# A change to a kernel

A Trainium2 kernel in Tile for eight cores. Each change is traced through the code before it is run; then its result is given, and at the end why.

## The inputs

From the reference program:

~~~python
kernel_name = 'mk_decoder_postln_d1_seqx_r8_050713'
~~~

The reference program's inputs, by name, type and shape, before any split over the cores:

~~~text
x: bfloat16 [4, 512, 128]
ctx_1024: bfloat16 [4, 32, 128]
L0_attn_Wq: bfloat16 [128, 128]
L0_attn_Wk: bfloat16 [128, 128]
L0_attn_Wv: bfloat16 [128, 128]
L0_attn_Wo: bfloat16 [128, 128]
L0_attn_bo: bfloat16 [128]
L0_xattn_Wq: bfloat16 [128, 1024]
L0_xattn_bq: bfloat16 [1024]
L0_xattn_Wk: bfloat16 [128, 1024]
L0_xattn_bk: bfloat16 [1024]
L0_xattn_Wv: bfloat16 [128, 1024]
L0_xattn_bv: bfloat16 [1024]
L0_xattn_Wo: bfloat16 [1024, 128]
L0_xattn_bo: bfloat16 [128]
L0_ffn_router_w: bfloat16 [128, 8]
L0_ffn_gate_proj: bfloat16 [8, 128, 352]
L0_ffn_up_proj: bfloat16 [8, 128, 352]
L0_ffn_down_proj: bfloat16 [8, 352, 128]
~~~

## The kernel

This version passes the check below. Lines that stand in the diff are not repeated here, as marked.

~~~python
import numpy as np
import ml_dtypes
from concourse import mybir
import concourse.bass as bass
# ... lines 5 to 343 stand in the diff
            cc.remote_dma_broadcast_einops(every[:], y[:].rearrange("p j d -> p (j d)"), remote_sem=recv, repeat="R p f -> S p R f")
            cc.wait_inc(recv, 16, acquire=[every[:]])
        of = out[:, :, :].rearrange("b t d -> (b t) d").rearrange("(r p j) d -> p r (j d)", r=8, j=2)
        for i in range(4):
            eng = nc.sync if i % 2 == 0 else nc.scalar
            eng.dma_start(out=of[:, 2 * i:2 * i + 2, :], in_=every[:, 2 * i:2 * i + 2, :])
~~~

## The check

Each version is built for the chip and then run in the instruction-level simulator with its race detector on. The run must end, and the outputs must be finite and agree with the reference within bounds. A version can fail by a data race, a semaphore race, a deadlock, NaN or inf, wrong values, a read of memory that it has not written, or a refusal by the build. The simulator fills memory that was never written with NaN and refuses most reads of bytes that still belong to an earlier tile. Tile gives a tile its slot at its first write; tiles of one tag take their slots in the order in which the code first writes them, while other ready work may be reordered; a deadlock over slots is found when the kernel is built.

## Change 1, to the kernel above

~~~diff
--- before.py
+++ after.py
@@ -5,339 +5,504 @@
 BF = mybir.dt.bfloat16
 F16 = mybir.dt.float16
 F32 = mybir.dt.float32
+F32R = mybir.dt.float32r
 U32 = mybir.dt.uint32
 ACT = mybir.ActivationFunctionType
 OP = mybir.AluOpType
 AX = mybir.AxisListType
+E = mybir.EngineType
 def input_shard_spec():
     b = ("core_a", "core_b")
     return {"x": (b, None, None), "ctx_1024": (b, None, None)}
 def _consts():
     p = np.arange(128)
-    ident = np.eye(128)
     head, dim = p // 8, p % 8
     cum = (dim[:, None] == dim[None, :]) & (head[:, None] <= head[None, :])
     blk = head[:, None] == head[None, :]
-    tri = p[None, :] >= p[:, None]
+    cen = np.eye(128) - 1.0 / 128
+    q = np.arange(64)
+    tok = 2 * (q % 32) + q // 32
+    s_tok = np.concatenate([tok, tok])
+    tri = tok[None, :] >= s_tok[:, None]
     neg = np.where(tri, 0.0, -1e30)
     m = np.arange(32)
-    xneg = np.stack([np.where(m[None, :] <= 2 * p[:, None] + j, 0.0, -1e30) for j in range(2)], 1).reshape(128, 64)
-    cols = np.concatenate([ident, cum, blk, tri, neg, xneg], 1)
+    xneg = np.where(m[None, :] <= s_tok[:, None], 0.0, -1e30)
+    xnegT = np.zeros((33, 256))
+    xnegT[:32, :64] = xneg[:64].T
+    xnegT[32] = 1.0
+    blk4 = (p // 32)[:, None] == np.arange(4)[None, :]
     mj = np.stack([(head % 4) == j for j in range(4)], 1)
-    return cols.astype(ml_dtypes.bfloat16), mj.astype(np.float32)
+    cols = np.concatenate([mj, blk4, cum, blk, cen, tri, neg], 1)
+    return cols.astype(ml_dtypes.bfloat16), xnegT.astype(ml_dtypes.bfloat16)
 def kernel(tc, ins, outs):
     nc = tc.nc
     out = outs[0]
     W = lambda n: ins["L0_" + n]
-    cb, cm = _consts()
+    cb, xn = _consts()
     cb_d = nc.inline_tensor(cb, name="cb")
-    cm_d = nc.inline_tensor(cm, name="cm")
-    nc.scalar.preload_act_table_set("natural_log_exp_and_others")
+    xn_d = nc.inline_tensor(xn, name="xn")
     mm = nc.tensor.matmul
     V, S, G = nc.vector, nc.scalar, nc.gpsimd
-    with tc.sbuf_pool(name="sb", bufs=1) as sb, tc.psum_pool(name="ps", bufs=8) as psp, nc.allow_low_precision(reason="16 bit intermediates"):
+    with tc.sbuf_pool(name="sb", bufs=1) as sb, tc.psum_pool(name="ps", bufs=1) as psp, nc.allow_low_precision(reason="16 bit intermediates"):
         def T(shape, dt, name):
             return sb.tile(shape, dt, name=name)
-        def P(shape, dt=F32):
-            return psp.tile(shape, dt, name="ps", tag="ps")
-        pid = T([128, 1], U32, "pid")
-        nc.sync.dma_start(out=pid[:], in_=nc.partition_id_tensor[:, :].partition_broadcast(128) if False else nc.partition_id_tensor[:, :].to_broadcast([128, 1]))
-        x_sb = T([128, 4, 128], BF, "x_sb")
-        nc.sync.dma_start(out=x_sb[:], in_=ins["x"][0].rearrange("(n p) d -> p n d", p=128))
-        cst = T([128, 704], BF, "cst")
-        nc.scalar.dma_start(out=cst[:], in_=cb_d[:, :])
-        mj = T([128, 4], F32, "mj")
-        nc.scalar.dma_start(out=mj[:], in_=cm_d[:, :])
-        wqkv = T([128, 3, 128], BF, "wqkv")
-        for i, n in enumerate(["Wq", "Wk", "Wv"]):
-            nc.sync.dma_start(out=wqkv[:, i, :], in_=W("attn_" + n)[:, :])
-        wo1 = T([128, 128], BF, "wo1")
-        nc.scalar.dma_start(out=wo1[:], in_=W("attn_Wo")[:, :])
-        bo1 = T([1, 128], BF, "bo1")
-        nc.scalar.dma_start(out=bo1[:], in_=W("attn_bo").unsqueeze(0) if False else W("attn_bo")[:].unsqueeze(0))
-        ctx = T([32, 128], BF, "ctx")
-        nc.scalar.dma_start(out=ctx[:], in_=ins["ctx_1024"][0])
-        xw_ = {}
-        for n in ["Wk", "Wq", "Wv"]:
-            t = T([128, 1024], BF, "x" + n)
-            nc.sync.dma_start(out=t[:], in_=W("xattn_" + n)[:, :])
-            xw_[n] = t
-        wo2 = T([128, 8, 128], BF, "xWo")
-        nc.sync.dma_start(out=wo2[:], in_=W("xattn_Wo")[:, :].rearrange("(c p) d -> p c d", p=128))
-        brow = T([1, 3, 1024], BF, "brow")
-        for i, n in enumerate(["bq", "bk", "bv"]):
-            nc.scalar.dma_start(out=brow[:, i, :], in_=W("xattn_" + n)[:].unsqueeze(0))
-        bo2 = T([1, 128], BF, "bo2")
-        nc.scalar.dma_start(out=bo2[:], in_=W("xattn_bo")[:].unsqueeze(0))
-        rw = T([128, 8], BF, "rw")
-        nc.scalar.dma_start(out=rw[:], in_=W("ffn_router_w")[:, :])
-        gw = T([128, 2816], BF, "gw")
-        uw = T([128, 2816], BF, "uw")
-        dw = T([128, 22, 128], BF, "dw")
-        nc.sync.dma_start(out=gw[:].rearrange("d (e f) -> d e f", e=8), in_=W("ffn_gate_proj")[:, :, :].rearrange("e d f -> d e f"))
-        nc.scalar.dma_start(out=uw[:].rearrange("d (e f) -> d e f", e=8), in_=W("ffn_up_proj")[:, :, :].rearrange("e d f -> d e f"))
-        nc.sync.dma_start(out=dw[:], in_=W("ffn_down_proj")[:, :, :].rearrange("e f d -> (e f) d").rearrange("(c p) d -> p c d", p=128))
-        ident, cum, blk, tri, neg = (cst[:, i * 128:(i + 1) * 128] for i in range(5))
-        xneg = cst[:, 640:704].rearrange("p (j m) -> p j m", j=2)
-        eps = T([128, 2], F32, "eps")
-        V.memset(eps[:, 0:1], 1e-6)
-        V.memset(eps[:, 1:2], 1e-5)
-        id16 = T([128, 128], F16, "id16")
-        V.tensor_copy(id16[:], ident)
-        ones = T([1, 128], BF, "ones")
-        V.memset(ones[:], 1.0)
-        o16 = T([1, 64], BF, "o16")
-        V.memset(o16[:], 1.0 / 16)
-        mhalf = T([128, 1], F32, "mhalf")
-        V.memset(mhalf[:], -0.5)
-        hi = T([128, 1], U32, "hi")
-        V.tensor_scalar(hi[:], pid[:], 1, None, OP.bitwise_and)
-        hf = T([128, 1], F32, "hf")
-        V.tensor_copy(hf[:], hi[:])
-        idh = T([128, 128], BF, "idh")
-        V.tensor_scalar(idh[:], ident, hf[:], None, OP.mult)
-        idn = T([128, 128], BF, "idn")
-        V.tensor_sub(idn[:], ident, idh[:])
-        px = P([128, 512])
-        for j in range(2):
-            s = px[:, j * 128:(j + 1) * 128]
-            mm(s, lhsT=x_sb[:, j, :], rhs=idn[:], start=True, stop=False)
-            mm(s, lhsT=x_sb[:, 2 + j, :], rhs=idh[:], start=False, stop=True)
-        for j in range(2):
-            mm(px[:, 256 + j * 128:384 + j * 128], lhsT=x_sb[:, j, :], rhs=idh[:], start=True, stop=True)
-        xto = T([128, 256], BF, "xto")
-        V.tensor_copy(xto[:], px[:, 0:256])
-        xtp = T([128, 256], BF, "xtp")
-        S.copy(xtp[:], px[:, 256:512])
-        pqk = P([128, 512])
-        mm(pqk[:, 0:256], lhsT=wqkv[:, 0, :], rhs=xto[:], start=True, stop=True)
-        mm(pqk[:, 256:512], lhsT=wqkv[:, 1, :], rhs=xto[:], start=True, stop=True)
-        pkv = []
-        for xt in (xtp, xto):
-            t = P([128, 2, 256])
+        NB = {"a": 4, "b": 2, "c": 2}
+        def P(tag, shape, dt=F32):
+            return psp.tile(shape, dt, name="ps" + tag, tag=tag, bufs=NB[tag])
+        def mmx(o, lhsT, rhs, start, stop, **k):
+            mm(o, lhsT=lhsT, rhs=rhs, start=start, stop=stop, skip_group_check=True, **k)
+        with tc.manual_schedule(engines={E.PE, E.Activation, E.DVE, E.SP, E.Pool}):
+            identf = T([128, 128], F32, "identf")
+            V.memset(identf[:], 0.0)
+            G.affine_select(out=identf[:], in_=identf[:], compare_op=OP.not_equal, fill=1.0, base=0, pattern=[[-1, 128]], channel_multiplier=1)
+            pid = T([128, 1], U32, "pid")
+            nc.sync.dma_start(out=pid[:], in_=nc.partition_id_tensor[:, :].to_broadcast([128, 1]))
+            x_sb = T([128, 2, 2, 128], BF, "x_sb")
+            xv = ins["x"][0].rearrange("(n p j) d -> p n j d", n=2, j=2)
+            nc.scalar.dma_start(out=x_sb[:, 0], in_=xv[:, 0])
+            nc.sync.dma_start(out=x_sb[:, 1], in_=xv[:, 1])
+            wqkv = T([128, 3, 128], BF, "wqkv")
+            nc.scalar.dma_start(out=wqkv[:, 1, :], in_=W("attn_Wk")[:, :])
+            nc.sync.dma_start(out=wqkv[:, 0, :], in_=W("attn_Wq")[:, :])
+            nc.sync.dma_start(out=wqkv[:, 2, :], in_=W("attn_Wv")[:, :])
+            cst = T([128, cb.shape[1]], BF, "cst")
+            nc.scalar.dma_start(out=cst[:], in_=cb_d[:, :])
+            xnegT = T([33, 256], BF, "xnegT")
+            nc.scalar.dma_start(out=xnegT[:], in_=xn_d[:, :])
+            nc.scalar.preload_act_table_set("natural_log_exp_and_others")
+            ctx = T([32, 128], BF, "ctx")
+            nc.sync.dma_start(out=ctx[:], in_=ins["ctx_1024"][0])
+            xw_ = {}
+            for n in ["Wk", "Wq", "Wv"]:
+                xw_[n] = T([128, 1024], BF, "x" + n)
+            nc.sync.dma_start(out=xw_["Wk"][:], in_=W("xattn_Wk")[:, :])
+            wo1 = T([128, 128], BF, "wo1")
+            nc.sync.dma_start(out=wo1[:], in_=W("attn_Wo")[:, :])
+            for n in ["Wq", "Wv"]:
+                nc.sync.dma_start(out=xw_[n][:], in_=W("xattn_" + n)[:, :])
+            wo2 = T([128, 8, 128], BF, "xWo")
+            nc.sync.dma_start(out=wo2[:], in_=W("xattn_Wo")[:, :].rearrange("(c p) d -> p c d", p=128))
+            brow = T([1, 3, 1024], BF, "brow")
+            for i, n in ((1, "bk"), (0, "bq"), (2, "bv")):
+                nc.gpsimd.dma_start(out=brow[:, i, :], in_=W("xattn_" + n)[:].unsqueeze(0))
+            bo1 = T([1, 128], BF, "bo1")
+            nc.gpsimd.dma_start(out=bo1[:], in_=W("attn_bo")[:].unsqueeze(0))
+            bo2 = T([1, 128], BF, "bo2")
+            nc.gpsimd.dma_start(out=bo2[:], in_=W("xattn_bo")[:].unsqueeze(0))
+            rw = T([128, 8], BF, "rw")
+            nc.gpsimd.dma_start(out=rw[:], in_=W("ffn_router_w")[:, :])
+            gw = T([128, 8, 352], BF, "gw")
+            uw = T([128, 8, 352], BF, "uw")
+            dw = T([128, 8, 3, 128], BF, "dw")
+            nc.sync.dma_start(out=gw[:], in_=W("ffn_gate_proj")[:, :, :].rearrange("e d f -> d e f"))
+            nc.sync.dma_start(out=uw[:], in_=W("ffn_up_proj")[:, :, :].rearrange("e d f -> d e f"))
+            for c in range(2):
+                nc.sync.dma_start(out=dw[:, :, c, :], in_=W("ffn_down_proj")[:, 128 * c:128 * c + 128, :].rearrange("e p d -> p e d"))
+            nc.sync.dma_start(out=dw[32:128, :, 2, :], in_=W("ffn_down_proj")[:, 256:352, :].rearrange("e p d -> p e d"))
+            warm = T([128, 512], BF, "warm")
+            V.memset(warm[:], 0.0)
+            pwarm = P("c", [128, 512])
+            def heat(n, w=512):
+                for _ in range(n):
+                    mmx(pwarm[:, 0:w], warm[:, 0:128], warm[:, 0:w], True, True)
+            heat(5)
+            ones = T([1, 32], BF, "ones")
+            V.memset(ones[:], 1.0)
+            o16 = T([1, 256], BF, "o16")
+            V.memset(o16[:], 1.0 / 16)
+            Vst = T([128, 4, 2, 128], F16, "Vst")
+            V.memset(Vst[:], 0.0)
+            eps = T([128, 2], F32, "eps")
+            V.memset(eps[:, 0:1], 1e-6)
+            V.memset(eps[:, 1:2], 1e-5)
+            mhalf = T([128, 1], F32, "mhalf")
+            V.memset(mhalf[:], -0.5)
+            J = T([128, 128], F32, "J")
+            V.memset(J[:], 1.0 / 128)
+            one32 = T([1, 256], F32, "one32")
+            V.memset(one32[:], 1.0)
+            ident = T([128, 128], BF, "ident")
+            V.tensor_copy(ident[:], identf[:])
+            hi = T([128, 1], U32, "hi")
+            V.tensor_scalar(hi[:], pid[:], 1, None, OP.bitwise_and)
+            hf = T([128, 1], F32, "hf")
+            V.tensor_copy(hf[:], hi[:])
+            idh = T([128, 128], BF, "idh")
+            V.tensor_scalar(idh[:], ident[:], hf[:], None, OP.mult)
+            idn = T([128, 128], BF, "idn")
+            V.tensor_sub(idn[:], ident[:], idh[:])
+            o = 0
+            cc_ = {}
+            for n, w in (("mj", 4), ("blk4", 4), ("cum", 128), ("blk", 128), ("cen", 128), ("tri", 64), ("neg", 64)):
+                cc_[n] = cst[:, o:o + w]
+                o += w
+            cum, blk, cen, tri, neg = (cc_[n] for n in ("cum", "blk", "cen", "tri", "neg"))
+            blk4h = cc_["blk4"]
+            px = P("a", [128, 512])
             for j in range(2):
-                mm(t[:, j, :], lhsT=xt[:, j * 128:(j + 1) * 128], rhs=wqkv[:, 1:3, :], start=True, stop=True)
-            pkv.append(t)
-        def feature(name, src, shape):
-            e = T(shape, F32, name + "e")
-            r = T(shape, F32, name + "r")
-            f = T(shape, F16, name + "f")
-            S.activation(e[:], src, ACT.Exp)
-            V.tensor_scalar_max(r[:], src, 0.0)
-            V.scalar_tensor_tensor(f[:], e[:], 1.0, r[:], OP.min, OP.add)
-            return f
-        qT = feature("q", pqk[:, 0:256], [128, 256])
-        kT = feature("k", pqk[:, 256:512], [128, 256])
-        Kp = feature("kp", pkv[0][:, :, 0:128], [128, 2, 128])
-        Ko = feature("ko", pkv[1][:, 0, 0:128], [128, 128])
-        Vp = T([128, 2, 128], F16, "Vp")
-        S.copy(Vp[:], pkv[0][:, :, 128:256])
-        Vo = T([128, 128], F16, "Vo")
-        S.copy(Vo[:], pkv[1][:, 0, 128:256])
-        Vm = T([128, 2, 4, 128], F16, "Vm")
-        G.memset(Vm[:], 0.0)
-        for a in range(2):
-            src = pkv[1][:, a, 128:256].rearrange("p (g j e) -> p j g e", g=4, j=4)
+                s = px[:, j * 128:(j + 1) * 128]
+                mm(s, lhsT=x_sb[:, 0, j, :], rhs=idn[:], start=True, stop=False)
+                mm(s, lhsT=x_sb[:, 1, j, :], rhs=idh[:], start=False, stop=True)
+            for j in range(2):
+                mm(px[:, 256 + j * 128:384 + j * 128], lhsT=x_sb[:, 0, j, :], rhs=idh[:], start=True, stop=True)
+            heat(1)
+            xto = T([128, 256], BF, "xto")
+            V.tensor_copy(xto[:].rearrange("d (c j p) -> d j c p", c=4, j=2), px[:, 0:256].rearrange("d (j c p) -> d j c p", j=2, c=4))
+            xtp = T([128, 256], BF, "xtp")
+            S.copy(xtp[:], px[:, 256:512])
+            id16 = T([128, 128], F16, "id16")
+            V.tensor_copy(id16[:], identf[:])
+            nid = T([128, 128], BF, "nid")
+            V.tensor_scalar(nid[:], ident[:], -1.0, None, OP.mult)
+            Jr = T([128, 128], F32R, "Jr")
+            G.tensor_copy(Jr[:], J[:])
+            idr = T([128, 128], F32R, "idr")
+            G.tensor_copy(idr[:], identf[:])
+            onesr = T([1, 256], F32R, "onesr")
+            G.tensor_copy(onesr[:], one32[:])
+            cenr = T([128, 128], F32R, "cenr")
+            G.tensor_copy(cenr[:], cen)
+            cm = T([33, 512], F16, "cm")
+            G.tensor_copy(cm[0:32, :].rearrange("k (h m) -> k h m", h=16), idn[0:32, 0:32].unsqueeze(1).to_broadcast([32, 16, 32]))
+            G.memset(dw[0:32, :, 2, :], 0.0)
+            rwf = T([128, 8], F32, "rwf")
+            G.tensor_copy(rwf[:], rw[:])
+            pqk = P("a", [128, 512])
+            mm(pqk[:, 256:512], lhsT=wqkv[:, 1, :], rhs=xto[:], start=True, stop=True)
+            mm(pqk[:, 0:256], lhsT=wqkv[:, 0, :], rhs=xto[:], start=True, stop=True)
+            pkv = P("a", [128, 2, 2, 128])
+            for j in range(2):
+                mm(pkv[:, 0, j, :], lhsT=xtp[:, j * 128:(j + 1) * 128], rhs=wqkv[:, 1, :], start=True, stop=True)
+            for j in range(2):
+                mm(pkv[:, 1, j, :], lhsT=xtp[:, j * 128:(j + 1) * 128], rhs=wqkv[:, 2, :], start=True, stop=True)
+            pV = P("a", [128, 4, 128])
+            for c in range(4):
+                for j2 in range(2):
+                    mmx(pV[64 * j2:64 * j2 + 64, c, :], xto[:, 64 * c:64 * c + 64], wqkv[:, 2, :], True, True, tile_position=(0, 64 * j2))
+            qk = T([128, 512], F16, "qk")
+            qke = T([128, 512], F16, "qke")
+            qT, kT = qk[:, 0:256], qk[:, 256:512]
+            Kp = T([128, 2, 128], F16, "Kp")
+            Kpe = T([128, 2, 128], F16, "Kpe")
+            S.activation(qke[:, 256:512], pqk[:, 256:512], ACT.Exp)
+            S.activation(qke[:, 0:256], pqk[:, 0:256], ACT.Exp)
+            S.activation(Kpe[:], pkv[:, 0], ACT.Exp)
+            def feature(f, src, e):
+                V.tensor_scalar(e, e, 1.0, None, OP.min)
+                V.scalar_tensor_tensor(f, src, 1.0, e, OP.add, OP.max)
+            feature(kT, pqk[:, 256:512], qke[:, 256:512])
+            feature(qT, pqk[:, 0:256], qke[:, 0:256])
+            pcol = P("b", [128, 64])
+            for i in (1, 0, 2):
+                for c in range(8):
+                    mm(pcol[:, 8 * i + c:8 * i + c + 1], lhsT=brow[:, i, c * 128:(c + 1) * 128], rhs=ones[:, 0:1], start=True, stop=True)
+            mm(pcol[:, 24:25], lhsT=bo1[:], rhs=ones[:, 0:1], start=True, stop=True)
+            mm(pcol[:, 32:64], lhsT=ctx[:], rhs=ident[0:32, 0:32], start=True, stop=True)
+            bc = T([128, 64], BF, "bc")
+            S.copy(bc[:], pcol[:])
+            bcol, ctxT = bc[:, 0:25], bc[:, 32:64]
+            for j2 in range(2):
+                r = slice(64 * j2, 64 * j2 + 64)
+                src = pV[r].rearrange("p c (g j e) -> p c g j e", g=4, j=4)
+                for jj in range(2):
+                    dst = Vst[r, :, jj, :].rearrange("p c (g j e) -> p c g j e", g=4, j=4)
+                    S.copy(dst[:, :, :, 2 * jj + j2, :], src[:, :, :, 2 * jj + j2, :])
+            Vp = T([128, 2, 128], F16, "Vp")
+            S.copy(Vp[:], pkv[:, 1])
+            mjf = T([128, 4], F32, "mjf")
+            V.tensor_copy(mjf[:], cc_["mj"])
+            Km = T([128, 4, 4, 64], F16, "Km")
             for j in range(4):
-                dst = Vm[:, a, j, :].rearrange("p (g k e) -> p g k e", g=4, k=4)[:, :, j, :]
-                V.tensor_copy(dst, src[:, j])
-        pS = P([128, 2, 128])
-        for a in range(2):
+                V.tensor_scalar(Km[:, :, j, :], kT.rearrange("d (c s) -> d c s", c=4), mjf[:, j:j + 1], None, OP.mult)
+            kv, kvp, kvf = {}, {}, {}
+            def heads_mm(n):
+                t = kvp[n] = P("b", [128, 8, 32])
+                for c in range(8):
+                    mm(t[:, c, :], lhsT=xw_[n][:, c * 128:(c + 1) * 128], rhs=ctxT, start=True, stop=True)
+            def heads_add(i, n):
+                f = T([128, 8, 32], F32, "kf" + n)
+                V.tensor_add(f[:], kvp[n][:], bcol[:, 8 * i:8 * i + 8].unsqueeze(2).to_broadcast([128, 8, 32]))
+                b = kv[n] = T([128, 2, 8, 32], F16, "kv" + n)
+                kvf[n] = f
+            def heads_split(n):
+                S.copy(kv[n][:, 0], kvf[n][:])
+                G.tensor_sub(kv[n][:, 1], kvf[n][:], kv[n][:, 0])
+            sc = [P("a", [128, 4, 2, 64]) for _ in range(4)]
+            for g in (0, 2):
+                mmx(sc[g][:].rearrange("p c q t -> p (c q) t"), ident[:], neg.unsqueeze(1).to_broadcast([128, 8, 64]), True, False)
+            heads_mm("Wk")
+            pkc = P("c", [128, 256])
+            mm(pkc[:], lhsT=cum, rhs=kT, start=True, stop=True)
+            pko = P("c", [128, 3, 128])
+            for c in range(3):
+                for j2 in range(2):
+                    mmx(pko[64 * j2:64 * j2 + 64, c, :], kT[:, 64 * c:64 * c + 64], id16[:], True, True, tile_position=(0, 64 * j2))
+            for jj in range(2):
+                for c in range(4):
+                    for g in range(4):
+                        gr = slice(32 * g, 32 * g + 32)
+                        mmx(sc[g][:, c, jj, :], Km[gr, c, 2 * jj:2 * jj + 2, :].rearrange("d j s -> d (j s)"), qT[gr, 64 * c:64 * c + 64], g % 2 == 1 and c == 0 and jj == 0, c == 3 and jj == 1, tile_position=(32 * g, 0))
+            qkc = T([128, 256], F16, "qkc")
+            V.tensor_mul(qkc[:], qT, pkc[:])
+            feature(Kp[:], pkv[:, 0], Kpe[:])
+            Ko = T([128, 3, 128], F16, "Ko")
+            S.copy(Ko[:], pko[:])
+            Am = T([128, 4, 4, 2, 64], F16, "Am")
+            def am(g):
+                if g % 2 == 0:
+                    S.activation(Am[:, g], sc[g][:], ACT.Relu)
+                else:
+                    V.tensor_mul(Am[:, g].rearrange("p c q t -> p (c q) t"), sc[g][:].rearrange("p c q t -> p (c q) t"), tri.unsqueeze(1).to_broadcast([128, 8, 64]))
+            for g in range(4):
+                am(g)
+            pden = P("c", [128, 256])
+            mm(pden[:], lhsT=blk, rhs=qkc[:], start=True, stop=True)
+            pS = P("c", [128, 4, 128])
             for j in range(2):
-                mm(pS[:, a, :], lhsT=Kp[:, j, :], rhs=Vp[:, j, :], start=(j == 0), stop=(j == 1 and a == 0))
-            if a == 1:
-                mm(pS[:, a, :], lhsT=Ko[:], rhs=Vo[:], start=False, stop=True)
-        Sm = T([128, 2, 128], F16, "Sm")
-        V.tensor_mul(Sm[:], pS[:], blk.unsqueeze(1).to_broadcast([128, 2, 128]))
-        pkc = P([128, 256])
-        mm(pkc[:], lhsT=cum, rhs=kT[:], start=True, stop=True)
-        qkc = T([128, 256], F16, "qkc")
-        V.tensor_mul(qkc[:], qT[:], pkc[:])
-        pden = P([128, 256])
-        mm(pden[:], lhsT=blk, rhs=qkc[:], start=True, stop=True)
-        lnz = T([128, 256], F32, "lnz")
-        S.activation(lnz[:], pden[:], ACT.Ln, bias=eps[:, 0:1])
-        z = T([128, 256], F32, "z")
-        S.activation(z[:], lnz[:], ACT.Exp, scale=-1.0)
-        Qm = T([128, 4, 256], F16, "Qm")
-        for j in range(4):
-            V.tensor_scalar(Qm[:, j, :], qT[:], mj[:, j:j + 1], None, OP.mult)
-        po = P([128, 256])
-        Am = T([128, 2, 4, 4, 128], F16, "Am")
-        for a in range(2):
-            ar = slice(a * 128, (a + 1) * 128)
-            for g in range(4):
+                mmx(pS[:], Kp[:, j, :], Vp[:, j, :].unsqueeze(1).to_broadcast([128, 4, 128]), j == 0, False)
+            for c in range(3):
+                for jj in range(2):
+                    mmx(pS[:, c + 1:4, :], Ko[:, c, :], Vst[:, c, jj, :].unsqueeze(1).to_broadcast([128, 3 - c, 128]), False, c == 2 and jj == 1)
+            Sm = T([128, 4, 128], F16, "Sm")
+            V.tensor_mul(Sm[:], pS[:], blk.unsqueeze(1).to_broadcast([128, 4, 128]))
+            lnz = T([128, 256], F32, "lnz")
+            S.activation(lnz[:], pden[:], ACT.Ln, bias=eps[:, 0:1])
+            z = T([128, 256], F32, "z")
+            S.activation(z[:], lnz[:], ACT.Exp, scale=-1.0)
+            pwt = P("b", [128, 128])
+            mm(pwt[:], lhsT=wo1[:], rhs=ident[:], start=True, stop=True)
+            wo1T = T([128, 128], BF, "wo1T")
+            S.copy(wo1T[:], pwt[:])
+            heads_add(1, "Wk")
+            heads_split("Wk")
+            wqT = T([128, 8, 128], BF, "wqT")
+            for h in range(2):
+                t = P("b", [128, 4, 128])
+                for c in range(4):
+                    mm(t[:, c, :], lhsT=xw_["Wq"][:, (4 * h + c) * 128:(4 * h + c + 1) * 128], rhs=ident[:], start=True, stop=True)
+                S.copy(wqT[:, 4 * h:4 * h + 4, :], t[:])
+            po = P("c", [128, 256])
+            for n, g in enumerate((0, 1, 2, 3)):
                 gr = slice(32 * g, 32 * g + 32)
-                t = P([128, 4, 128])
-                use_act = g % 2 == 0
-                if use_act:
-                    mm(t[:], lhsT=id16[:], rhs=neg.unsqueeze(1).to_broadcast([128, 4, 128]), start=True, stop=False)
-                mm(t[:], lhsT=kT[gr, ar], rhs=Qm[gr, :, ar], start=not use_act, stop=True, tile_position=(32 * g, 0))
-                if use_act:
-                    S.activation(Am[:, a, g], t[:], ACT.Relu)
+                for c in range(4):
+                    for jj in range(2):
+                        mmx(po[gr, 64 * c:64 * c + 64], Vst[:, c, jj, gr], Am[:, g, c, jj, :], c == 0 and jj == 0, False, tile_position=(0, 32 * g))
+            for c in range(4):
+                mmx(po[:, 64 * c:64 * c + 64], Sm[:, c, :], qT[:, 64 * c:64 * c + 64], False, c == 3)
+            outn = T([128, 256], F32R, "outn")
+            V.tensor_mul(outn[:], po[:], z[:])
+            pwc = P("b", [128, 256])
+            mm(pwc[:, 0:128], lhsT=wo1T[:], rhs=cen, start=True, stop=True)
+            mm(pwc[0:1, 128:256], lhsT=bcol[:, 24:25], rhs=cen, start=True, stop=True)
+            woc = T([128, 128], F32R, "woc")
+            S.copy(woc[:], pwc[:, 0:128])
+            bor = T([1, 128], F32R, "bor")
+            S.copy(bor[:], pwc[0:1, 128:256])
+            heads_mm("Wv")
+            heads_add(2, "Wv")
+            heads_split("Wv")
+            pu1 = P("c", [128, 256])
+            mm(pu1[:], lhsT=cen, rhs=xto[:], start=True, stop=False)
+            mm(pu1[:], lhsT=bor[:], rhs=onesr[:], start=False, stop=False)
+            mm(pu1[:], lhsT=woc[:], rhs=outn[:], start=False, stop=True)
+            pvs = {}
+            def var_T(name, src):
+                sq = T([128, 256], F32R, name + "sq")
+                S.activation(sq[:], src, ACT.Square)
+                pv = pvs[name] = P("c", [128, 256])
+                mm(pv[:], lhsT=Jr[:], rhs=sq[:], start=True, stop=True)
+            def rstd_T(name):
+                ln = T([128, 256], F32, name + "ln")
+                S.activation(ln[:], pvs[name][:], ACT.Ln, bias=eps[:, 1:2])
+                rs = T([128, 256], F32, name + "rs")
+                S.activation(rs[:], ln[:], ACT.Exp, scale=-0.5)
+                return rs
+            A = T([128, 512], F32R, "A")
+            VOT = T([128, 512], F32R, "VOT")
+            pA = [P("b", [128, 2, 8, 32]) for _ in range(2)]
+            for c in range(8):
+                for hh in range(2):
+                    hr = slice(64 * hh, 64 * hh + 64)
+                    for k in range(2):
+                        mmx(pA[hh][:, 0, c, :], wqT[hr, c, :], kv["Wk"][hr, k, c, :], k == 0, k == 1, tile_position=(64 * hh, 0))
+            for c in range(8):
+                for hh in range(2):
+                    hr = slice(64 * hh, 64 * hh + 64)
+                    mmx(pA[hh][32:33, 1, c, :], bcol[hr, c:c + 1], kv["Wk"][hr, 0, c, :], True, True, tile_position=(64 * hh, 32))
+            var_T("l1", pu1[:])
+            V.tensor_copy(A[:, 0:256], pA[0][:, 0].rearrange("p c m -> p (c m)"))
+            V.tensor_copy(A[:, 256:512], pA[1][:, 0].rearrange("p c m -> p (c m)"))
+            rs1 = rstd_T("l1")
+            S.copy(cm[32:33, 0:256], pA[0][32:33, 1].rearrange("p c m -> p (c m)"))
+            S.copy(cm[32:33, 256:512], pA[1][32:33, 1].rearrange("p c m -> p (c m)"))
+            x1r = T([128, 256], F32R, "x1r")
+            V.tensor_mul(x1r[:], pu1[:], rs1[:])
+            pT = [P("b", [128, 8, 32]) for _ in range(2)]
+            for hh in range(2):
+                mmx(pT[hh][:].rearrange("p c m -> p (c m)"), bo2[:], o16[:], True, False)
+            for c in range(8):
+                for hh in range(2):
+                    hr = slice(64 * hh, 64 * hh + 64)
+                    for k in range(2):
+                        mmx(pT[hh][:, c, :], wo2[hr, c, :], kv["Wv"][hr, k, c, :], False, k == 1, tile_position=(64 * hh, 0))
+            S.copy(VOT[:, 0:256], pT[0][:].rearrange("p c m -> p (c m)"))
+            S.copy(VOT[:, 256:512], pT[1][:].rearrange("p c m -> p (c m)"))
+            psc, psT, mx, eT, rcs = [], [], [], [], []
+            for a in range(2):
+                t = P("a", [128, 16, 32])
+                mmx(t[:].rearrange("p h m -> p (h m)"), xnegT[:, 128 * a:128 * a + 128], cm[:], True, False)
+                psc.append(t)
+            for h in range(2):
+                t = P("a", [128, 2, 256])
+                for q in range(2):
+                    c = 256 * h + 128 * q
+                    mmx(t[:, q, :], cm[:, c:c + 128], xnegT[:], q == 0, False)
+                psT.append(t)
+            for a in range(2):
+                mmx(psc[a][:], x1r[:, 128 * a:128 * a + 128], A[:], False, True)
+            for h in range(2):
+                for q in range(2):
+                    c = 256 * h + 128 * q
+                    mmx(psT[h][:, q, :], A[:, c:c + 128], x1r[:], False, False)
+            pVO = P("b", [128, 4, 128])
+            for q in range(4):
+                mm(pVO[:, q, :], lhsT=VOT[:, 128 * q:128 * q + 128], rhs=cenr[:], start=True, stop=True)
+            VO = T([128, 4, 128], F32R, "VO")
+            S.copy(VO[:], pVO[:])
+            pu2 = P("c", [128, 256])
+            mmx(pu2[:], idr[:], x1r[:], True, False)
+            for h in range(2):
+                m_ = T([128, 2, 8], BF, f"mx{h}")
+                for a in range(2):
+                    V.tensor_reduce(m_[:, a, :], psc[a][:, 8 * h:8 * h + 8, :], axis=AX.X, op=OP.max)
+                for a in range(2):
+                    for q in range(2):
+                        for i in range(4):
+                            mmx(psT[h][32 * i:32 * i + 32, q, 128 * a:128 * a + 128], m_[:, a, 4 * q + i:4 * q + i + 1].to_broadcast([128, 32]), nid[:], False, a == 1, tile_position=(0, 32 * i))
+                e = T([128, 2, 256], F16, f"eT{h}")
+                S.activation(e[:], psT[h][:], ACT.Exp, scale=0.125)
+                eT.append(e)
+            for h in range(2):
+                t = P("b", [128, 2, 8])
+                for a in range(2):
+                    for q in range(2):
+                        mm(t[:, a, 4 * q:4 * q + 4], lhsT=eT[h][:, q, 128 * a:128 * a + 128], rhs=blk4h, start=True, stop=True)
+                r = T([128, 2, 8], F32, f"rc{h}")
+                V.reciprocal(r[:], t[:])
+                rh = T([128, 2, 2, 8], F16, f"rh{h}")
+                V.tensor_copy(rh[:, 0], r[:])
+                V.tensor_sub(rh[:, 1], r[:], rh[:, 0])
+                rcs.append(rh)
+                t = P("a", [128, 2, 256])
+                for k in range(2):
+                    for a in range(2):
+                        for q in range(2):
+                            for i in range(4):
+                                mmx(t[32 * i:32 * i + 32, q, 128 * a:128 * a + 128], rcs[h][:, k, a, 4 * q + i:4 * q + i + 1].to_broadcast([128, 32]), id16[:], k == 0 and a == 0 and q == 0, k == 1, tile_position=(0, 32 * i))
+                rcs[h] = t
+            for h in range(2):
+                pm = T([128, 2, 256], F32R, f"pm{h}")
+                V.tensor_mul(pm[:], eT[h][:], rcs[h][:])
+                for q in range(2):
+                    mmx(pu2[:], VO[:, 2 * h + q, :], pm[:, q, :], False, h == 1 and q == 1)
+            var_T("l2", pu2[:])
+            rs2 = rstd_T("l2")
+            junk = T([128, 1], F32, "junk")
+            S.activation(junk[:], rs2[:, 0:1], ACT.Silu)
+            x2f = T([128, 2, 128], F32, "x2f")
+            V.tensor_mul(x2f[:].rearrange("d j (c p) -> d j c p", c=4), pu2[:].rearrange("d (c j p) -> d j c p", c=4, j=2), rs2[:].rearrange("d (c j p) -> d j c p", c=4, j=2))
+            x2h = T([128, 2, 128], F16, "x2h")
+            V.tensor_copy(x2h[:], x2f[:])
+            y = T([128, 2, 128], BF, "y")
+            xw = T([128, 2, 8, 128], F16, "xw")
+            units = [(j, c0) for j in range(2) for c0 in range(0, 24, 4)]
+            F0 = (0, 128, 224)
+            sgs, acts, pds, prs, wns = {}, {}, {}, {}, {}
+            def gate(u):
+                j, c0 = units[u]
+                pg = P("a", [128, 4, 128])
+                for i in range(4):
+                    e, k = divmod(c0 + i, 3)
+                    mm(pg[:, i, :], lhsT=gw[:, e, F0[k]:F0[k] + 128], rhs=x2h[:, j, :], start=True, stop=True)
+                sgs[u] = sb.tile([128, 4, 128], BF, name="sg", tag="sg", bufs=7)
+                S.activation(sgs[u][:], pg[:], ACT.Silu)
+            def up(u):
+                j, c0 = units[u]
+                pu = P("a", [128, 4, 128])
+                for i in range(4):
+                    e, k = divmod(c0 + i, 3)
+                    mm(pu[:, i, :], lhsT=uw[:, e, F0[k]:F0[k] + 128], rhs=xw[:, j, e, :], start=True, stop=True)
+                acts[u] = sb.tile([128, 4, 128], BF, name="ac", tag="ac", bufs=4)
+                V.tensor_mul(acts[u][:], sgs[u][:], pu[:])
+            def down(u):
+                j, c0 = units[u]
+                if j not in pds:
+                    pds[j] = P("c", [128, 128])
+                    mm(pds[j][:], lhsT=x2h[:, j, :], rhs=id16[:], start=True, stop=False)
+                for i in range(4):
+                    mm(pds[j][:], lhsT=acts[u][:, i, :], rhs=dw[:, (c0 + i) // 3, (c0 + i) % 3, :], start=False, stop=(c0 + i == 23))
+            def logits(j):
+                prs[j] = P("b", [128, 8])
+                mm(prs[j][:], lhsT=x2f[:, j, :], rhs=rwf[:], start=True, stop=True)
+            def route(j):
+                pr = prs[j]
+                m8 = T([128, 8], F32, f"m8{j}")
+                V.max(m8[:], pr[:])
+                nb = T([128, 1], F32, f"nb{j}")
+                V.tensor_scalar(nb[:], m8[:, 0:1], m8[:, 1:2], -0.5, OP.add, OP.mult)
+                th = T([128, 8], F32, f"th{j}")
+                S.activation(th[:], pr[:], ACT.Tanh, bias=nb[:])
+                mk = T([128, 8], F32, f"mk{j}")
+                V.tensor_scalar(mk[:], pr[:], m8[:, 1:2], 0.5, OP.is_ge, OP.mult)
+                wn = wns[j] = T([128, 8], F16, f"wn{j}")
+                return lambda: V.scalar_tensor_tensor(wn[:], th[:], 1.0, mk[:], OP.add, OP.mult)
+            def spread(j, q, pool=False):
+                pw = P("b", [128, 4, 128])
+                for e in range(4):
+                    mm(pw[:, e, :], lhsT=wns[j][:, 4 * q + e:4 * q + e + 1].to_broadcast([128, 128]), rhs=id16[:], start=True, stop=True)
+                xb = x2h[:, j, :].unsqueeze(1).to_broadcast([128, 4, 128])
+                if pool:
+                    wb = T([128, 4, 128], F16, f"wb{j}{q}")
+                    S.copy(wb[:], pw[:])
+                    G.tensor_mul(xw[:, j, 4 * q:4 * q + 4, :], wb[:], xb)
                 else:
-                    V.tensor_mul(Am[:, a, g], t[:], tri.unsqueeze(1).to_broadcast([128, 4, 128]))
-            mm(po[:, ar], lhsT=Sm[:, a, :], rhs=qT[:, ar], start=True, stop=False, skip_group_check=True)
-            for g in range(4):
-                gr = slice(32 * g, 32 * g + 32)
-                for j in range(4):
-                    mm(po[gr, ar], lhsT=Vm[:, a, j, gr], rhs=Am[:, a, g, j, :], start=False, stop=(j == 3), tile_position=(0, 32 * g), skip_group_check=True)
-        outn = T([128, 128, 2], F16, "outn")
-        V.tensor_mul(outn[:].rearrange("p t j -> p (t j)"), po[:], z[:])
-        pctx = P([128, 32])
-        mm(pctx[:], lhsT=ctx[:], rhs=ident[0:32, 0:32], start=True, stop=True)
-        ctxT = T([128, 32], BF, "ctxT")
-        V.tensor_copy(ctxT[:], pctx[:])
-        bd = {}
-        for i, n in ((1, "Wk"), (2, "Wv")):
-            t = P([128, 8, 32])
-            for c in range(8):
-                mm(t[:, c, :], lhsT=xw_[n][:, c * 128:(c + 1) * 128], rhs=ctxT[:], start=True, stop=False)
-                mm(t[:, c, :], lhsT=brow[:, i, c * 128:(c + 1) * 128], rhs=ones[:, 0:32], start=False, stop=True)
-            b = T([128, 8, 64], F16, "bd" + n)
-            G.memset(b[:], 0.0)
-            V.tensor_copy(b[0:64, :, 0:32], t[0:64])
-            V.tensor_copy(b[64:128, :, 32:64], t[64:128])
-            bd[n] = b
-        pwq = P([128, 8, 128], BF)
-        for c in range(8):
-            nc.tensor.transpose(pwq[:, c, :], xw_["Wq"][:, c * 128:(c + 1) * 128], ident)
-        wqT = T([128, 8, 128], BF, "wqT")
-        S.copy(wqT[:], pwq[:])
-        pbq = P([128, 8])
-        for c in range(8):
-            mm(pbq[:, c:c + 1], lhsT=brow[:, 0, c * 128:(c + 1) * 128], rhs=ones[:, 0:1], start=True, stop=True)
-        bqc = T([128, 8], BF, "bqc")
-        V.tensor_copy(bqc[:], pbq[:])
-        pA = P([128, 8, 64])
-        pc = P([1, 8, 64])
-        for c in range(8):
-            mm(pA[:, c, :], lhsT=wqT[:, c, :], rhs=bd["Wk"][:, c, :], start=True, stop=True)
-        for c in range(8):
-            mm(pc[:, c, :], lhsT=bqc[:, c:c + 1], rhs=bd["Wk"][:, c, :], start=True, stop=True)
-        A = T([128, 512], F16, "A")
-        V.tensor_copy(A[:], pA[:].rearrange("p c m -> p (c m)"))
-        crow = T([1, 512], F16, "crow")
-        S.copy(crow[:], pc[:].rearrange("p c m -> p (c m)"))
-        pVO = P([128, 4, 128])
-        for c in range(8):
-            d = pVO[64 * (c % 2):64 * (c % 2) + 64, c // 2, :]
-            mm(d, lhsT=bd["Wv"][:, c, :], rhs=wo2[:, c, :], start=True, stop=False, tile_position=(0, 64 * (c % 2)))
-            mm(d, lhsT=o16[:], rhs=bo2[:], start=False, stop=True, tile_position=(0, 64 * (c % 2)))
-        VO = T([128, 4, 128], F16, "VO")
-        S.copy(VO[:], pVO[:])
-        def layernorm(name, src, dst, act_pow=True):
-            st = T([128, 6], F32, name + "st")
-            mv = T([128, 2], F32, name + "mv")
-            rs = T([128, 1], F32, name + "rs")
-            V.bn_stats(st[:], src)
-            V.bn_aggr(mv[:], st[:])
-            if act_pow:
-                ln = T([128, 1], F32, name + "ln")
-                S.activation(ln[:], mv[:, 1:2], ACT.Ln, bias=eps[:, 1:2])
-                S.activation(rs[:], ln[:], ACT.Exp, scale=-0.5)
-            else:
-                ve = T([128, 1], F32, name + "ve")
+                    V.tensor_mul(xw[:, j, 4 * q:4 * q + 4, :], pw[:], xb)
+            def norm3(j):
+                st = T([128, 6], F32, f"st{j}")
+                mv = T([128, 2], F32, f"mv{j}")
+                ve = T([128, 1], F32, f"ve{j}")
+                rs = T([128, 1], F32, f"rs{j}")
+                V.bn_stats(st[:], pds[j][:])
+                V.bn_aggr(mv[:], st[:])
                 V.tensor_scalar_add(ve[:], mv[:, 1:2], 1e-5)
                 G.tensor_tensor(rs[:], ve[:], mhalf[:], OP.pow)
-            V.tensor_scalar(dst, src, mv[:, 0:1], rs[:], OP.subtract, OP.mult)
-        xtv = xto[:].rearrange("p (t j) -> p t j", j=2)
-        x1 = T([128, 2, 128], F16, "x1")
-        x1T = T([128, 2, 128], F16, "x1T")
-        Pm = T([128, 2, 16, 32], F16, "Pm")
-        PT = T([128, 2, 4, 128], F16, "PT")
-        x2 = T([128, 2, 128], F16, "x2")
-        x2T = T([128, 2, 128], F16, "x2T")
-        xw = T([128, 8, 2, 128], F16, "xw")
-        for j in range(2):
-            pp = P([128, 128])
-            mm(pp[:], lhsT=outn[:, :, j], rhs=wo1[:], start=True, stop=False)
-            mm(pp[:], lhsT=xtv[:, :, j], rhs=ident, start=False, stop=False)
-            mm(pp[:], lhsT=ones[:], rhs=bo1[:], start=False, stop=True)
-            layernorm(f"l1{j}", pp[:], x1[:, j, :])
-            pt = P([128, 128], F16)
-            nc.tensor.transpose(pt[:], x1[:, j, :], id16[:])
-            V.tensor_copy(x1T[:, j, :], pt[:])
-            psc = P([128, 16, 32])
-            mm(psc[:], lhsT=ones[:], rhs=crow[:], start=True, stop=False)
-            mm(psc[:], lhsT=idn[:], rhs=xneg[:, j, :].unsqueeze(1).to_broadcast([128, 16, 32]), start=False, stop=False)
-            mm(psc[:], lhsT=x1T[:, j, :], rhs=A[:], start=False, stop=True)
-            mx = T([128, 16], F32, f"mx{j}")
-            V.tensor_reduce(mx[:], psc[:], axis=AX.X, op=OP.max)
-            sh = T([128, 16, 32], F32, f"sh{j}")
-            V.tensor_sub(sh[:], psc[:], mx[:].unsqueeze(2).to_broadcast([128, 16, 32]))
-            ex = T([128, 16, 32], F16, f"ex{j}")
-            S.activation(ex[:], sh[:], ACT.Exp, scale=0.125)
-            sm = T([128, 16], F32, f"sm{j}")
-            V.tensor_reduce(sm[:], ex[:], axis=AX.X, op=OP.add)
-            rc = T([128, 16], F32, f"rc{j}")
-            V.reciprocal(rc[:], sm[:])
-            V.tensor_mul(Pm[:, j], ex[:], rc[:].unsqueeze(2).to_broadcast([128, 16, 32]))
-            ptp = P([128, 4, 128], F16)
-            for c in range(4):
-                nc.tensor.transpose(ptp[:, c, :], Pm[:, j, 4 * c:4 * c + 4, :].rearrange("p h m -> p (h m)"), id16[:])
-            S.copy(PT[:, j], ptp[:])
-            p2 = P([128, 128])
-            mm(p2[:], lhsT=x1T[:, j, :], rhs=id16[:], start=True, stop=False)
-            for c in range(4):
-                mm(p2[:], lhsT=PT[:, j, c, :], rhs=VO[:, c, :], start=False, stop=(c == 3))
-            layernorm(f"l2{j}", p2[:], x2[:, j, :])
-            pt = P([128, 128], F16)
-            nc.tensor.transpose(pt[:], x2[:, j, :], id16[:])
-            V.tensor_copy(x2T[:, j, :], pt[:])
-            pr = P([128, 8])
-            mm(pr[:], lhsT=x2T[:, j, :], rhs=rw[:], start=True, stop=True)
-            m8 = T([128, 8], F32, f"m8{j}")
-            V.max(m8[:], pr[:])
-            dl = T([128, 8], F32, f"dl{j}")
-            V.tensor_scalar(dl[:], pr[:], m8[:, 0:1], None, OP.subtract)
-            el = T([128, 8], F32, f"el{j}")
-            S.activation(el[:], dl[:], ACT.Exp)
-            we = T([128, 8], F32, f"we{j}")
-            ws = T([128, 1], F32, f"ws{j}")
-            V.scalar_tensor_tensor(we[:], pr[:], m8[:, 1:2], el[:], OP.is_ge, OP.mult, accum_out=ws[:])
-            wr = T([128, 1], F32, f"wr{j}")
-            V.reciprocal(wr[:], ws[:])
-            wn = T([128, 8], F16, f"wn{j}")
-            V.tensor_scalar(wn[:], we[:], wr[:], None, OP.mult)
-            for q in range(2):
-                pw = P([128, 4, 128])
-                for e in range(4):
-                    i = q * 4 + e
-                    mm(pw[:, e, :], lhsT=wn[:, i:i + 1].to_broadcast([128, 128]), rhs=id16[:], start=True, stop=True)
-                V.tensor_mul(xw[:, 4 * q:4 * q + 4, j, :], pw[:], x2T[:, j, :].unsqueeze(1).to_broadcast([128, 4, 128]))
-        pd = [P([128, 128]) for _ in range(2)]
-        for j in range(2):
-            mm(pd[j][:], lhsT=x2T[:, j, :], rhs=id16[:], start=True, stop=False)
-        x2f = x2T[:].rearrange("p j t -> p (j t)")
-        xwf = xw[:].rearrange("p e j t -> p e (j t)")
-        actp = sb
-        for c2 in range(11):
-            pg = P([128, 2, 256])
-            pu = P([128, 2, 256])
-            for i in range(2):
-                c = 2 * c2 + i
-                f0 = c * 128
-                mm(pg[:, i, :], lhsT=gw[:, f0:f0 + 128], rhs=x2f, start=True, stop=True)
-                f = 0
-                while f < 128:
-                    e = (f0 + f) // 352
-                    n = min(128 - f, 352 * (e + 1) - f0 - f)
-                    while f % 64 and n > 32 or f % 128 and n > 64:
-                        n = 32 if f % 64 else 64
-                    mm(pu[f:f + n, i, :], lhsT=uw[:, f0 + f:f0 + f + n], rhs=xwf[:, e, :], start=True, stop=True, skip_group_check=True)
-                    f += n
-            sg = sb.tile([128, 2, 256], BF, name="sg", tag="sg", bufs=3)
-            S.activation(sg[:], pg[:], ACT.Silu)
-            ac = sb.tile([128, 2, 256], BF, name="ac", tag="ac", bufs=3)
-            V.tensor_mul(ac[:], sg[:], pu[:])
-            for i in range(2):
-                c = 2 * c2 + i
-                for j in range(2):
-                    mm(pd[j][:], lhsT=ac[:, i, j * 128:(j + 1) * 128], rhs=dw[:, c, :], start=False, stop=(c == 21))
-        y = T([128, 2, 128], BF, "y")
-        for j in range(2):
-            layernorm(f"l3{j}", pd[j][:], y[:, j, :], act_pow=False)
+                return lambda: V.tensor_scalar(y[:, j, :], pds[j][:], mv[:, 0:1], rs[:], OP.subtract, OP.mult)
+            logits(0)
+            logits(1)
+            r0 = route(0)
+            r1 = route(1)
+            r0()
+            r1()
+            for u in range(3):
+                gate(u)
+            spread(0, 0)
+            gate(3)
+            spread(0, 1, True)
+            n3 = None
+            for u in range(12):
+                if u + 4 < 12:
+                    gate(u + 4)
+                up(u)
+                if u in (1, 2):
+                    spread(1, u - 1, True)
+                if u:
+                    down(u - 1)
+                if u == 7:
+                    n3 = norm3(0)
+                if u == 8:
+                    n3()
+            down(11)
+            norm3(1)()
         every = T([128, 8, 256], BF, "every")
         with tc.collective(replica_groups=[list(range(8))], shared_outs=[every[:]], sems=1) as cc:
             (recv,) = cc.sems
~~~

### Trace

1. Hunks in order.
 - Constants: `_consts` now packs mj, blk4, cum, blk, cen, tri, neg, plus a 33x256 `xnegT`.
 - Pools: the PSUM pool is split into tags a (4 slots), b (2) and c (2), eight banks in all. The body sits in `tc.manual_schedule`.
 - Loads: these are spread over sync, scalar and gpsimd. `dw` becomes [128,8,3,128] with a zeroed strip, and `warm` matmuls are added.
 - Linear attention: four chunks of 64 tokens, with `Vst`, `Km`, `sc`, `pko`, `pS`, `po`.
 - Small columns: `pcol` [128,64] gathers bias columns and the ctx transpose, and `bc` copies it.
 - Cross attention: a transposed form with `pA`, `pT`, `psc`, `psT`, `rcs`, `pu2`, in float32r.
 - MoE: `gate`, `up`, `down`, `route`, `spread`, `norm3`. The collective tail is unchanged.

2. Token order. `xv` is "(n p j) d", so token = 256n+2p+j. `xto` column 64c+32j+p holds token 64c+2p+j, and `tok = 2*(q%32)+q//32` gives 2p+j at q=32j+p. The two agree. `px` sums slot 0 times `idn` and slot 1 times `idh`, each pair start then stop before the next pair begins.

3. Do the tag a slots deadlock? First writes run px, pqk, pkv, pV, then sc[0] and sc[2] (the `neg` matmuls), then sc[1] and sc[3] in the score loop. The last read of `pkv` is `feature(Kp[:], pkv[:, 0], Kpe[:])`, written after that loop, so PE may wait at sc[1] or sc[3] for VectorE. VectorE's work before it is `Km` and `V.tensor_mul(qkc[:], qT, pkc[:])`, and the `pkc` matmul precedes the loop on PE. VectorE can therefore reach the Kp feature without any score matmul, and no cycle forms.

4. Remaining tag a: psc[0], psc[1], psT[0], psT[1] follow the four `am` reads. The two `rcs` tiles follow the last `tensor_reduce` on psc. For gate and up, four gates run first, each released by its Silu. At trip u=0, gate(4) precedes up(0), and the last trip is up(11). Live `sg` tiles peak at five of seven, and `ac` at two of four.

5. Tag b order: pcol, Wk, pwt, two wqT tiles, pwc, Wv, pA0, pA1, pT0, pT1, pVO, two sums, two logits, four spreads. Each tile's last read stands before the first write of the tile two later: for example, `heads_add(1, "Wk")` precedes the first wqT tile, and the `cm[32:33]` copies precede pT. Tag c: pwarm, pkc, pko, pden, pS, po, pu1, variance 1, pu2, variance 2, pds0, pds1. The same holds, since `heat(1)` ends pwarm before pkc.

6. Written bits in shared banks. Odd `sc[g]` starts only at c=0, jj=0. By the Trainium skill's page on PSUM, that clears the bank's bits on every quadrant written, so later columns overwrite and then add. In `po`, each quadrant starts at c=0, jj=0; c=0, jj=1 adds; c=1, jj=0 meets clear bits; the `Sm` matmuls add. In `psT`, q=0 starts and q=1 overwrites. In `rcs`, start comes at k=0, a=0, q=0 for each i, that is, for each quadrant; the last trip, k=1, adds. In `pA`, k=0 and k=1 are adjacent for each bank. All of these sums are sound.

7. Do row tiles share a bank? `sc[g]`, `pA[hh]` and `pT[hh]` each own a bank per row group. `pT[1]` first takes a K=1 matmul from partition 0, then row tile 64. The skill warns of different row tiles in one bank, while TensorE writes are also said to land in issue order. The bo2 matmul carries no tile position, so whether it counts as a small row tile is not printed. This is a residual risk.

8. Masks and softmax. `cm[0:32]` repeats `idn[0:32,0:32]`, which vanishes on odd cores, so those tokens are unmasked. Row 32 of `cm` comes from the two ScalarE copies, so all 33 rows are written. The head order 8h+4q+i matches `m_[:, a, 4q+i]`. The bf16 rounding of the maximum shifts every m of a token alike, so it cancels.

9. Norms. `cen` holds 127/128 and -1/128, both exact in bf16. `woc`, `bor` and `VO` are centred, so mean square equals variance. The gate form 0.5(1+tanh((l1-l2)/2)) is the two-way softmax. For `dw`, slice 2 covers features 224 to 351. Partitions 0 to 31 are zeroed and 32 to 127 hold 256 to 351, so the repeated features contribute nothing.

10. Operand rules. GpSimd operands (`idn`, `cen`, `J`, `kvf`, `wb`, `ve`) are all in SBUF. Float32r matmuls pair float32r with float32r, and float32 logits pair with `rwf`. VectorE operations take one PSUM tensor each.

11. Is everything that is read written? `pcol = P("b", [128, 64])`. The bias loop with i=1, 0, 2 and c=0..7 writes column 8i+c: first trip 8, middle trip 4 (i=0), last trip 23. That covers 0 to 23. `pcol[:, 24:25]` adds column 24 and `pcol[:, 32:64]` adds 32 to 63. Columns 25 to 31 have no writer.

12. Who reads them? `S.copy(bc[:], pcol[:])` reads all 64 columns, so seven fp32 columns on 128 partitions are read unwritten. Could an older tile have filled them? `pcol` is the first tile of tag b, and earlier PSUM tiles are of tags a and c, so nothing has touched that bank. Does a start flag fill them? The skill says the clear affects bits only and leaves data alone. The bytes therefore hold the simulator's fill, NaN. Later use is `bcol = bc[:, 0:25]` and `ctxT = bc[:, 32:64]`, so the NaN columns of `bc` reach no result. The read itself stands on every schedule.

13. Other whole-tile reads: `pko` (3x128), `pA[hh][:, 0]`, `pwc[:, 0:128]`, `pT`, `pV` and `Vst` (memset first) are fully written. `pA[hh][32:33, 1]` reads only its written row.

14. Weighing. The one certain fault is the copy of `pcol` columns 25 to 31, a read of never-written PSUM early on ScalarE, met on every schedule. The row-tile question in `pT[1]` is only possible and comes later. The forecast is a refusal of that unwritten read. The doubt is that the NaN dies in unused columns of `bc`, so a check of outputs alone would not see it.

Verdict before the run: it reads memory that it has not written, or goes out of bounds (chance of passing: 36 in 100).

### Result

The version read memory that it had not written, or went out of bounds.

~~~text
concourse.bass_interp.WorkerFailure: Worker process crashed during simulation: 1 (exit code 1), 2 (exit code 1), 3 (exit code 1), 4 (exit code 1), 5 (exit code 1), 6 (exit code 1), 7 (exit code 1), 8 (exit code 1)
Worker 1 raised RuntimeError: Attempt to read data for psum tensor psb_241 (id: 6) accessed memory that's partially uninitialized
(The other workers' errors are in this exception's `raised`, and on stderr.)
~~~

## Trying a fix

Steps 11 and 12 already found this fault. The message's partially uninitialized psum tensor psb_241 is a tag b tile, matching `pcol`, whose columns 25 to 31 `S.copy(bc[:], pcol[:])` reads. The copy must be limited to the two written ranges that `bcol` and `ctxT` use.

~~~diff
--- before.py
+++ after.py
@@ -200,5 +200,6 @@
             mm(pcol[:, 32:64], lhsT=ctx[:], rhs=ident[0:32, 0:32], start=True, stop=True)
             bc = T([128, 64], BF, "bc")
-            S.copy(bc[:], pcol[:])
+            S.copy(bc[:, 0:25], pcol[:, 0:25])
+            S.copy(bc[:, 32:64], pcol[:, 32:64])
             bcol, ctxT = bc[:, 0:25], bc[:, 32:64]
             for j2 in range(2):
~~~

Columns 0 to 24 and 32 to 63 all have writers, and nothing reads columns 25 to 31 of `bc`, so the unwritten read is gone. Both copies stand on ScalarE before the next tag b tile, so the order stays and no space is added. The main risk is a later fault that this early stop hid: accuracy in the float32r chain, or the row tiles that share a bank in `pT[1]`. Chance of passing: 77 in 100.

The patched version passed the check.

The run confirms that no unwritten column is read once the copy is split. The patch cures the fault and leaves the results in `bc` that later code uses as they were. It costs one more ScalarE copy and gives up no part of the change. The pass settles nothing about what the row tiles in `pT[1]` do on a chip, and the patched version was not run on one.

## Why change 1 failed

The deciding rule comes from the check: PSUM that was never written may as a rule not be read, even where the result goes unused. Before the change, `pbq` and `pctx` were separate tiles, each filled completely before its copy, so no gap lay between them. Only the checker objects: the PSUM page of the Trainium skill says that data persists from earlier kernels, so a chip would copy stale values that nothing consumes.

The trace in hindsight. The forecast before the run was right, and steps 11 and 12 decided it.

Step 10 says "VectorE operations take one PSUM tensor each", which fails for `V.tensor_copy(id16[:], identf[:])`, which takes none; at most one is the true count. Step 6 is loose on the odd `sc[g]`: each column block `sc[g][:, c, jj, :]` is written by one matmul, so the later columns overwrite and nothing is added there; its conclusion still holds.

The doubt in step 14, that the NaN "dies in unused columns", is settled: the read itself is refused. The row-tile question of step 7 on `pT[1]` did not stop the patched version, which keeps those lines; that pass settles nothing about the chip.

To carry over. When several small matmul results are packed into one PSUM tile and evacuated by a single copy, list the columns each matmul writes and compare their union with the columns the copy reads, even where later code ignores the gap.
